# A change to a kernel

A Trainium2 kernel in Tile. Each change is traced through the code before it is run; then its result is given, and at the end why.

## The inputs

From the reference program:

~~~python
kernel_name = 'mk_xattn_ffn_d2_seqx_r4_43a457'
~~~

The reference program's inputs, by name, type and shape:

~~~text
x: float32 [16, 256, 256]
ctx_1024: float32 [16, 256, 256]
L0_xattn_igate_w: float32 [8, 768]
L0_xattn_igate_b: float32 [8]
L0_xattn_fgate_w: float32 [8, 768]
L0_xattn_fgate_b: float32 [8]
L0_xattn_ln_scale: float32 [256]
L0_ffn_gate_w: float32 [16, 256]
L0_ffn_Wg: float32 [16, 512, 256]
L0_ffn_Wu: float32 [16, 512, 256]
L0_ffn_Wd: float32 [16, 256, 512]
L0_ffn_Ws_g: float32 [512, 256]
L0_ffn_Ws_u: float32 [512, 256]
L0_ffn_Ws_d: float32 [256, 512]
L1_ffn_Wg: float32 [256, 8]
L1_ffn_bg: float32 [8]
L1_ffn_W1: float32 [8, 256, 1024]
L1_ffn_b1: float32 [8, 1024]
L1_ffn_W2: float32 [8, 1024, 256]
L1_ffn_b2: float32 [8, 256]
L1_ffn_gamma: float32 [256]
L1_ffn_beta: float32 [256]
~~~

## The kernel

This version passes the check below. Parts that the changes do not touch are left out, as marked.

~~~python
from contextlib import ExitStack
import concourse.bass as bass
import concourse.tile as tile
from concourse import mybir
from concourse.masks import make_identity
from concourse._compat import with_exitstack
F32 = mybir.dt.float32
U32 = mybir.dt.uint32
I32 = mybir.dt.int32
DRAM = bass.MemoryType.DRAM
AF = mybir.ActivationFunctionType
ALU = mybir.AluOpType
AX = mybir.AxisListType
PSUM = bass.MemoryType.PSUM
P = 128
B, S, D = 16, 256, 256
HB = B // 2
NT = B * S // P
NH, DH = 8, 32
E0, F0, CAP = 16, 512, 32
E1, H1 = 8, 1024
LN_EPS = 1e-5
CELL_EPS = 1e-6
BIG = 1e30
TT = 256
NJ = B * S * 2 // TT + E1 - 1
NE = -((E1 * (TT - 1) - B * S) // TT)
RS = B * S
XROWS = E1 * RS + E1 * TT
INIT = 512
XW = D + 2
PK_B1 = 2 * H1 + (H1 // P) * D
PK_B2 = PK_B1 + H1 // P
PK = PK_B2 + D
LOWEST = -3e38
@with_exitstack
def xattn_ffn_kernel(ctx: ExitStack, tc: tile.TileContext, ins, out: bass.AP):
    nc = tc.nc
    x_d, ctx_d, ctxT_d = ins["x"], ins["ctx"], ins["ctxT"]
    const = ctx.enter_context(tc.tile_pool(name="const", bufs=1))
    stat = ctx.enter_context(tc.tile_pool(name="stat", bufs=2))
    xs = const.tile([P, NT, D], F32, name="xs")
    x_v = x_d.rearrange("(n p) d -> p n d", p=P)
    for i in range(0, NT, 4):
        nc.sync.dma_start(xs[:, i : i + 4, :], x_v[:, i : i + 4, :])
    ident = const.tile([P, P], F32, name="ident")
    make_identity(nc, ident)
    zeros = const.tile([P, P], F32, name="zeros")
    nc.vector.memset(zeros, 0.0)
    causal = const.tile([P, 3, P], F32, name="causal")
    nc.vector.memset(causal, 1.0)
    for k in (0, 2):
        nc.gpsimd.affine_select(
            out=causal[:, k, :], in_=causal[:, k, :], pattern=[[1, P]], base=0,
            channel_multiplier=-1, compare_op=ALU.is_ge, fill=0.0,
        )
    ones = const.tile([P, S], F32, name="ones")
    nc.vector.memset(ones, 1.0)
    iota_s = const.tile([P, S], F32, name="iota_s")
    nc.gpsimd.iota(iota_s, pattern=[[1, S]], base=0, channel_multiplier=0,
                   allow_small_or_imprecise_dtypes=True)
    iota_p = const.tile([P, 2], F32, name="iota_p")
    nc.gpsimd.iota(iota_p, pattern=[[P, 2]], base=0, channel_multiplier=1,
                   allow_small_or_imprecise_dtypes=True)
    before_m = const.tile([P, P], F32, name="before_m")
    nc.vector.memset(before_m, 1.0)
    nc.gpsimd.affine_select(
        out=before_m, in_=before_m, pattern=[[1, P]], base=-1, channel_multiplier=-1,
        compare_op=ALU.is_ge, fill=0.0,
    )
    ones_m = const.tile([P, P], F32, name="ones_m")
    nc.vector.memset(ones_m, 1.0)
    idf = const.tile([P, NT], F32, name="idf")
    nc.gpsimd.iota(idf, pattern=[[P, NT]], base=0, channel_multiplier=1,
                   allow_small_or_imprecise_dtypes=True)
    dram = ctx.enter_context(tc.tile_pool(name="dram", bufs=1, space=DRAM))
    xg_d = dram.tile([XROWS, XW], F32, name="xg_d")
    acc_d = dram.tile([B * S + INIT, D], F32, name="acc_d")
    blank = const.tile([P, INIT // P, XW], F32, name="blank")
    nc.vector.memset(blank, 0.0)
    nc.gpsimd.iota(blank[:, :, D + 1], pattern=[[1, INIT // P]], base=B * S,
                   channel_multiplier=INIT // P, allow_small_or_imprecise_dtypes=True)
    def blank_rows(k, n):
        parts = XROWS // INIT
        for r in range(parts * k // n, parts * (k + 1) // n):
            nc.sync.dma_start(
                xg_d[r * INIT : (r + 1) * INIT, :].rearrange("(p j) c -> p (j c)", p=P),
                blank.rearrange("p j c -> p (j c)"),
            )
        if k == 0:
            nc.sync.dma_start(
                acc_d[B * S :, :].rearrange("(p j) d -> p j d", p=P), blank[:, :, 0:D]
            )
    def rsqrt(var, n, name):
        ve = stat.tile([P, n], F32, tag="rs_ve", name=f"{name}_ve")
        nc.vector.tensor_scalar(ve, var, LN_EPS, None, ALU.add)
        r = stat.tile([P, n], F32, tag="rs_r", name=f"{name}_r")
        nc.scalar.activation(r, ve, AF.Sqrt)
        nc.vector.reciprocal(r, r)
        t = stat.tile([P, n], F32, tag="rs_t", name=f"{name}_t")
        nc.vector.tensor_tensor(t, ve, r, ALU.mult)
        nc.vector.tensor_tensor(t, t, r, ALU.mult)
        nc.vector.tensor_scalar(t, t, -0.5, 1.5, ALU.mult, ALU.add)
        nc.vector.tensor_tensor(r, r, t, ALU.mult)
        return r
    def rsqrt_v(var, n, name, pool=None):
        ve = stat.tile([P, n], F32, tag="rv_ve", name=f"{name}_ve", padded_shape=[P, NT])
        nc.vector.tensor_scalar(ve, var, LN_EPS, None, ALU.add)
        hi = stat.tile([P, n], I32, tag="rv_hi", name=f"{name}_hi", padded_shape=[P, NT])
        nc.vector.tensor_scalar(hi, ve.bitcast(I32), 1, None, ALU.logical_shift_right)
        if pool is None:
            r = stat.tile([P, n], F32, tag="rv_r", name=f"{name}_r", padded_shape=[P, NT])
        else:
            r = pool.tile([P, n], F32, tag=f"rv_{name[:2]}", name=f"{name}_r", bufs=4)
        nc.vector.tensor_scalar(r.bitcast(I32), hi, -1.0, float(0x5F3759DF), ALU.mult, ALU.add)
        t = stat.tile([P, n], F32, tag="rv_t", name=f"{name}_t", padded_shape=[P, NT])
        for _ in range(3):
            nc.vector.scalar_tensor_tensor(t, r, -0.5, r, ALU.mult, ALU.mult)
            nc.vector.tensor_tensor(t, t, ve, ALU.mult)
            nc.vector.scalar_tensor_tensor(r, t, 1.5, r, ALU.add, ALU.mult)
        return r
    def stats(mv, i, src):
        st = stat.tile([P, 6], F32, tag="bnst", name="bnst", bufs=6)
        nc.vector.bn_stats(st, src)
        nc.vector.bn_aggr(mv[:, i, :], st)
    def new_mv(name):
        return stat.tile([P, NT, 2], F32, tag="mv", name=name)
    def normalize(dst, src, mv, r, i):
        nc.vector.tensor_scalar(dst, src, mv[:, i, 0:1], r[:, i : i + 1], ALU.subtract, ALU.mult)
    mv2 = new_mv("mv2")
    with ExitStack() as ph:
        wide = ph.enter_context(tc.tile_pool(name="a_wide", bufs=1))
        qT = wide.tile([P, 2, B, S], F32, name="qT")
        ctxT = wide.tile([P, 2, B, S], F32, name="ctxT")
        gw = wide.tile([P, 6, 2 * NH], F32, name="gw")
        gw4 = wide.tile([P, 4, 32], F32, name="gw4")
        gb = wide.tile([P, 1], F32, name="gb")
        lnsc = wide.tile([P, D], F32, name="lnsc")
# ... lines 139 to 149 left out
        cneg = wide.tile([P, P], F32, name="cneg")
# ... lines 151 to 154 left out
        bmk = wide.tile([P, 4, DH], F32, name="bmk")
# ... lines 156 to 164 left out
        La = wide.tile([P, B, P], F32, name="La")
        Rm = wide.tile([P, 4, P], F32, name="Rm")
# ... lines 167 to 178 left out
        w1T = wide.tile([P, P], F32, name="w1T")
        nmT = wide.tile([P, 2, P], F32, name="nmT")
        sel = wide.tile([P, 4, 32], F32, name="sel")
# ... lines 182 to 184 left out
        gq = wide.tile([P, P], F32, name="gq")
        with ExitStack() as pg:
            gp = pg.enter_context(tc.tile_pool(name="g_sb", bufs=1))
            qp = pg.enter_context(tc.tile_pool(name="g_q", bufs=3))
            ps_t = pg.enter_context(tc.tile_pool(name="g_pst", bufs=3, space=PSUM))
            ps_g = pg.enter_context(tc.tile_pool(name="g_psg", bufs=1, space=PSUM))
            for k in range(4):
                mv1 = gp.tile([P, 8, 2], F32, tag="mv1", name=f"mv1_{k}", bufs=2)
# ... lines 193 to 195 left out
                nr1 = gp.tile([P, 8], F32, tag="nr1", name=f"nr1_{k}", bufs=2)
                nc.vector.scalar_tensor_tensor(nr1, mv1[:, :, 0], -1.0, r1, ALU.mult, ALU.mult)
                for b in range(4 * k, 4 * k + 4):
                    q = qp.tile([P, 2, D], F32, tag="q", name=f"q_{b}")
# ... lines 200 to 203 left out
                    pt = ps_t.tile([P, 2, S], F32, tag="pt", name=f"pt_{b}")
# ... lines 205 to 211 left out
            gps = ps_g.tile([P, 2, 512], F32, name="gps")
# ... lines 213 to 222 left out
            gs = gp.tile([P, 4, S], F32, name="gs")
            nc.scalar.activation(gs.rearrange("p b s -> p (b s)"),
                                 gps.rearrange("p k c -> p (k c)"), AF.Identity, bias=gb)
            g_d = dram.tile([2, P, S], F32, name="g_d")
# ... lines 227 to 232 left out
            ig = gp.tile([P, S], F32, name="ig")
            fg = gp.tile([P, S], F32, name="fg")
            nc.sync.dma_start(fg, g_d[1])
            nc.sync.dma_start(ig, g_d[0])
            ef = gp.tile([P, S], F32, name="ef")
# ... lines 238 to 240 left out
            lf = gp.tile([P, S], F32, name="lf")
            nc.vector.scalar_tensor_tensor(lf, fg, 0.0, ef, ALU.min, ALU.subtract)
            cs = gp.tile([P, S], F32, name="cs")
            nc.vector.tensor_tensor_scan(cs, ones, lf, 0.0, ALU.mult, ALU.add)
            aa = gp.tile([P, S], F32, name="aa")
            nc.vector.tensor_tensor(aa, ig, cs, ALU.subtract)
            Mx = gp.tile([P, S], F32, name="Mx")
            nc.vector.tensor_tensor_scan(Mx, aa, aa, LOWEST, ALU.max, ALU.max)
            nM = gp.tile([P, S], F32, name="nM")
            nc.vector.tensor_scalar(nM, Mx, -1.0, None, ALU.mult)
            a_d = dram.tile([2, P, S], F32, name="a_d")
# ... lines 252 to 262 left out
            nm = gp.tile([P, S], F32, name="nm")
            nc.vector.tensor_tensor(nm, cs, Mx, ALU.add)
            w1 = gp.tile([P, P], F32, name="w1")
# ... lines 266 to 268 left out
            pw = ps_t.tile([P, 2, S], F32, tag="pt", name="pw1")
# ... lines 270 to 275 left out
        with ExitStack() as pa:
            dp = pa.enter_context(tc.tile_pool(name="at_d", bufs=2))
            cp = pa.enter_context(tc.tile_pool(name="at_c", bufs=3))
            sp = pa.enter_context(tc.tile_pool(name="at_s", bufs=2))
            hp = pa.enter_context(tc.tile_pool(name="at_h", bufs=3))
            np_ = pa.enter_context(tc.tile_pool(name="at_n", bufs=2))
            ps_a = pa.enter_context(tc.tile_pool(name="at_psa", bufs=2, space=PSUM))
            ps_q = pa.enter_context(tc.tile_pool(name="at_psq", bufs=2, space=PSUM))
            ps_m = pa.enter_context(tc.tile_pool(name="at_psm", bufs=2, space=PSUM))
            dts, cts, qks, hts, nss, cks, sts = {}, {}, {}, {}, {}, {}, {}
            zcs = [wide.tile([P, 2, 4, 32], F32, name=f"zc_{k}") for k in range(2)]
            for zc in zcs:
                nc.gpsimd.memset(zc, 0.0)
            def fetch(b):
                ck = cp.tile([P, 2, D], F32, tag="ck", name=f"ck_{b}")
                nc.sync.dma_start(ck, ctx_d[b].rearrange("(t p) d -> p t d", p=P))
                cks[b] = ck
            def state(b):
                ck, pairs = cks[b], slice(b * NH, (b + 1) * NH)
                v1 = sp.tile([P, 2, P + 4], F32, tag="v1", name=f"v1_{b}")
# ... lines 296 to 303 left out
                st = ps_m.tile([P, 2, 256], F32, tag="m", name=f"st_{b}")
# ... lines 305 to 307 left out
                gbc = ps_m.tile([P, 2, 256], F32, tag="m", name=f"gbc_{b}")
# ... lines 309 to 315 left out
                bd = sp.tile([P, 2, P], F32, tag="bd", name=f"bd_{b}")
# ... lines 317 to 327 left out
                qg = sp.tile([P, 2, P], F32, tag="qg", name=f"qg_{b}")
                nc.vector.tensor_tensor(qg, qT[:, :, b, P:S], gbc[:, :, 0:P], ALU.mult)
                sts[b] = bd, zc, qg
            def decay(b, u):
                if u == 0:
                    dts[b] = dp.tile([P, 4, 4, P], F32, tag="dt", name=f"dt_{b}")
                rows = slice(32 * u, 32 * u + 4 + B)
                ar = ps_a.tile([P, 4, P], F32, tag="ar", name=f"ar_{b}_{u}")
# ... lines 336 to 344 left out
            def scores(b):
                for p in range(2):
                    qk = ps_q.tile([P, 2, 4, P], F32, tag="qk", name=f"qk_{b}_{p}")
                    for u in range(4):
                        c, cols = u // 2, slice((u % 2) * P, (u % 2 + 1) * P)
                        for j in range(2):
                            rows = slice(DH * (2 * p + j), DH * (2 * p + j + 1))
                            nc.tensor.matmul(qk[:, j, u, :], ctxT[rows, c, b, cols],
                                             qT[rows, c, b, cols], start=True, stop=True)
                    qks[b, p] = qk
            def weigh(b):
                ct = dp.tile([P, 4, 4, P], F32, tag="ct", name=f"ct_{b}")
                for p in range(2):
                    two = slice(2 * p, 2 * p + 2)
                    nc.vector.scalar_tensor_tensor(
                        ct[:, two].rearrange("p j u s -> p (j u s)"),
                        qks.pop((b, p)).rearrange("p j u s -> p (j u s)"), DH ** -0.5,
                        dts[b][:, two].rearrange("p j u s -> p (j u s)"), ALU.mult, ALU.mult,
                    )
                cts[b] = ct
            def values(b):
                ct, ck = cts.pop(b), cks.pop(b)
                bd, zc, qg = sts.pop(b)
                hT = ps_m.tile([P, 2, S], F32, tag="m", name=f"hT_{b}")
# ... lines 369 to 383 left out
                hs = hp.tile([P, 2, S], F32, tag="hs", name=f"hs_{b}")
                nc.scalar.copy(hs, hT)
                hts[b] = hs
                ns = ps_m.tile([P, P], F32, tag="m", name=f"ns_{b}", padded_shape=[P, 512])
# ... lines 388 to 395 left out
                nb = hp.tile([P, P], F32, tag="nb", name=f"nb_{b}")
# ... lines 397 to 399 left out
            def finish(b):
                g = b // 4
                pt = ps_m.tile([P, 2, 2, P], F32, tag="m", name=f"ht_{b}")
                for th in range(2):
                    for c in range(2):
                        nc.tensor.transpose(pt[:, th, c, :], hts[b][:, c, th * P : (th + 1) * P],
                                            ident)
                pd = ps_m.tile([P, 4, 32], F32, tag="m", name=f"pd_{b}", padded_shape=[P, 16, 32])
                nc.tensor.transpose(pd.rearrange("p j i -> p (j i)"), nss.pop(b), ident)
                sums = pd[:, :, 0:4].rearrange("p j (c t) -> p t c j", c=2)
                nmb = nmT[:, :, b * NH : (b + 1) * NH].rearrange("p t (c j) -> p t c j", c=2)
                den = np_.tile([P, 2, 2, 4], F32, tag="den", name=f"den_{b}")
                for th in range(2):
                    nc.vector.tensor_tensor(den[:, th], sums[:, th], nmb[:, th], ALU.max)
                    nc.vector.scalar_tensor_tensor(den[:, th], sums[:, th], -1.0, den[:, th],
                                                   ALU.mult, ALU.max)
                nc.vector.tensor_scalar(den, den, CELL_EPS, None, ALU.add)
                nc.vector.reciprocal(den, den)
                if b % 4 == 0:
                    hhs[g] = (np_.tile([P, 8, D], F32, tag="hh", name=f"hh_{g}"),
                              np_.tile([P, 8, 2], F32, tag="mvh", name=f"mvh_{g}"))
                hh, mvh = hhs[g]
                i = 2 * (b % 4)
                nc.vector.tensor_tensor(
                    hh[:, i : i + 2, :].rearrange("p t (h e) -> p t h e", e=DH),
                    pt.rearrange("p t c (j e) -> p t (c j) e", e=DH),
                    den.rearrange("p t c j -> p t (c j)").unsqueeze(3).to_broadcast([P, 2, NH, DH]),
                    ALU.mult,
                )
                for k in (i, i + 1):
                    stats(mvh, k, hh[:, k, :])
                if b % 4 < 3:
                    return
                rh = rsqrt_v(mvh[:, :, 1], 8, f"rh_{g}")
                nrh = np_.tile([P, 8], F32, tag="nrh", name=f"nrh_{g}")
                nc.vector.scalar_tensor_tensor(nrh, mvh[:, :, 0], -1.0, rh, ALU.mult, ALU.mult)
                for bb in range(4):
                    two = slice(2 * bb, 2 * bb + 2)
                    tok = slice(8 * g + 2 * bb, 8 * g + 2 * bb + 2)
                    for k in (2 * bb, 2 * bb + 1):
                        nc.scalar.activation(hh[:, k, :], hh[:, k, :], AF.Identity,
                                             bias=nrh[:, k : k + 1], scale=rh[:, k : k + 1])
                    nc.gpsimd.tensor_tensor(
                        hh[:, two, :], hh[:, two, :], lnsc.unsqueeze(1).to_broadcast([P, 2, D]),
                        ALU.mult,
                    )
                    nc.gpsimd.tensor_tensor(xs[:, tok, :], xs[:, tok, :], hh[:, two, :], ALU.add)
                    for k in (0, 1):
                        i = 8 * g + 2 * bb + k
                        stats(mv2, i, xs[:, i, :])
            fetch(0)
            fetch(1)
# ... lines 452 to 473 left out
    h2_d = [dram.tile([HB * S, D], F32, name=f"h2_d{k}") for k in range(2)]
    x2_d = [dram.tile([HB * S, D], F32, name=f"x2_d{k}") for k in range(2)]
    acc_v = acc_d[0 : B * S, :].rearrange("(n p) d -> p n d", p=P)
    work = ctx.enter_context(ExitStack())
    work.enter_context(tc.manual_schedule(engines={mybir.EngineType.PE}))
    keep = work.enter_context(tc.tile_pool(name="keep", bufs=1, reuse_waits="tile"))
    big = work.enter_context(tc.tile_pool(name="big", bufs=3, reuse_waits="tile"))
    wp = work.enter_context(tc.tile_pool(name="e_w", bufs=2, reuse_waits="tile"))
    xp = work.enter_context(tc.tile_pool(name="e_x", bufs=3, reuse_waits="tile"))
    hid = work.enter_context(tc.tile_pool(name="e_hid", bufs=2, reuse_waits="tile"))
    cp = work.enter_context(tc.tile_pool(name="l_ctx", bufs=3, reuse_waits="tile"))
    qp = work.enter_context(tc.tile_pool(name="l_q", bufs=4, reuse_waits="tile"))
    tp = work.enter_context(tc.tile_pool(name="t_tmp", bufs=2, reuse_waits="tile"))
    sg = work.enter_context(tc.tile_pool(name="t_stage", bufs=3, reuse_waits="tile"))
    ps_t = work.enter_context(tc.tile_pool(name="pst", bufs=1, space=PSUM, reuse_waits="tile"))
    ps_m = work.enter_context(tc.tile_pool(name="psm", bufs=3, space=PSUM, reuse_waits="tile"))
    ps_o = work.enter_context(tc.tile_pool(name="pso", bufs=2, space=PSUM, reuse_waits="tile"))
    ps_a = work.enter_context(tc.tile_pool(name="psa", bufs=2, space=PSUM, reuse_waits="tile"))
    now, later = [0], {}
    def after(n, fn, *args):
        later.setdefault(now[0] + n, []).append((fn, args))
    def piece():
        now[0] += 1
        for fn, args in later.pop(now[0], []):
            fn(*args)
    r2s, nr2s = [], []
    for k in range(4):
        r2 = rsqrt_v(mv2[:, 8 * k : 8 * k + 8, 1], 8, f"r2_{k}", keep)
        nr2 = keep.tile([P, 8], F32, name=f"nr2_{k}")
        nc.vector.scalar_tensor_tensor(nr2, mv2[:, 8 * k : 8 * k + 8, 0], -1.0, r2,
                                       ALU.mult, ALU.mult)
        r2s.append(r2)
        nr2s.append(nr2)
    bmask = keep.tile([P, HB], F32, name="bmask")
    nc.vector.tensor_reduce(bmask, ident.rearrange("p (b e) -> p b e", e=E0), AX.X, ALU.add)
    jmask = keep.tile([P, 4], F32, name="jmask")
    nc.vector.tensor_tensor(jmask, bmask[:, 0:4], bmask[:, 4:8], ALU.add)
    gmask = keep.tile([P, 2, E0], F32, name="gmask")
    nc.vector.tensor_reduce(gmask, ident.rearrange("p (n j e) -> p n e j", n=2, j=4), AX.X,
                            ALU.add)
    base = keep.tile([P, 2], F32, name="base")
# ... lines 515 to 517 left out
    slot_i = [keep.tile([P, 2, E0], U32, name=f"slot_i{k}") for k in range(2)]
    slot_w = [keep.tile([P, 2, E0], F32, name=f"slot_w{k}") for k in range(2)]
    rwT = keep.tile([P, 2, 32], F32, name="rwT")
    nc.vector.memset(rwT, 0.0)
    nc.sync.dma_start(rwT[:, :, 0:E0], ins["gate_wT"].rearrange("(c p) e -> p c e", p=P))
    def new_h2T(k):
        t = big.tile([P, PK], F32, tag="big", name=f"h2T_{k}")
        return t[:, 0 : 4096].rearrange("p (g c k t) -> p g c k t", g=4, c=2, k=4)
    h2Ts = [new_h2T(0)]
    ws = big.tile([P, PK], F32, tag="big", name="ws")
# ... lines 528 to 532 left out
    nc.sync.dma_start(wsd, ins["Ws_dT"].rearrange("(c p) d -> p c d", p=P))
    h2Ts.append(new_h2T(1))
    wg = keep.tile([P, 2, E1], F32, name="wg1")
    bg = keep.tile([P, E1], F32, name="bg1")
    nc.sync.dma_start(wg, ins["Wg1"].rearrange("(c p) e -> p c e", p=P))
    nc.sync.dma_start(bg, ins["bg"].partition_broadcast(P))
    start = keep.tile([P, E1], F32, name="start")
    nc.vector.tensor_scalar(start, iota_s[:, 0:E1], float(RS), None, ALU.mult)
    lgs = {}
    def enter(g):
        h2 = hid.tile([P, 4, D], F32, tag="ht", name=f"h2_{g}", padded_shape=[P, 8, D])
        for k in range(4):
            i = 4 * g + k
            nc.scalar.activation(h2[:, k, :], xs[:, i, :], AF.Identity,
                                 bias=nr2s[i // 8][:, i % 8 : i % 8 + 1],
                                 scale=r2s[i // 8][:, i % 8 : i % 8 + 1])
        nc.sync.dma_start(
            h2_d[g // 4][(g % 4) * 512 : (g % 4 + 1) * 512, :]
            .rearrange("(k p) d -> p k d", p=P), h2,
        )
        for c in range(2):
            pt = ps_m.tile([P, 4, P], F32, tag="mm", name=f"h2t_{g}_{c}")
            for k in range(4):
                nc.tensor.transpose(pt[:, k, :], h2[:, k, c * P : (c + 1) * P], ident)
            if c == 0:
                nc.scalar.copy(h2Ts[g // 4][:, g % 4, c], pt)
            else:
                nc.vector.tensor_copy(h2Ts[g // 4][:, g % 4, c], pt)
    def logits(g):
        if g % 4 == 0:
            lgs[g // 4] = ps_t.tile([P, 512], F32, tag="pt", name=f"lg_{g // 4}")
        j = g % 4
        for c in range(2):
            nc.tensor.matmul(lgs[g // 4][32 * j : 32 * j + 32, :], rwT[:, c, :],
                             h2Ts[g // 4][:, j, c].rearrange("p k t -> p (k t)"),
                             start=(c == 0), stop=(c == 1))
        if j == 3:
            lgT = tp.tile([P, 4, P], F32, tag="nT", name=f"lgT_{g // 4}")
            nc.vector.tensor_copy(lgT.rearrange("p k t -> p (k t)"), lgs.pop(g // 4))
            after(1, choose_1, g // 4, lgT)
    def choose_1(hb, lgT):
        pl = ps_a.tile([P, 2, 2, 4, 32], F32, tag="pa", name=f"lt_{hb}")
# ... lines 575 to 578 left out
        lmax = tp.tile([P, 4, 4], F32, tag="lmax", name=f"lmax_{hb}", bufs=1)
        nc.vector.tensor_reduce(lmax, lg, AX.X, ALU.max)
        ex = qp.tile([P, 4, 4, E0], F32, tag="q3", name=f"ex_{hb}", padded_shape=[P, 8, 4, E0])
# ... lines 582 to 586 left out
        lsum = tp.tile([P, 4, 4], F32, tag="lsum", name=f"lsum_{hb}", bufs=1)
        nc.vector.tensor_reduce(lsum, ex, AX.X, ALU.add)
        nc.vector.reciprocal(lsum, lsum)
        scr = qp.tile([P, 2, 4, 2, E0], F32, tag="q3", name=f"scr_{hb}",
# ... lines 591 to 597 left out
    def choose_2(hb, scr):
        ps = ps_a.tile([P, 2, P], F32, tag="pa", name=f"scT_{hb}", padded_shape=[P, 4, P])
# ... lines 600 to 602 left out
        def fresh(name):
            return qp.tile([P, S], F32, tag="q3", name=name, padded_shape=[P, 2 * S])
        left = fresh(f"left_{hb}")
        nc.vector.tensor_copy(left, ps.rearrange("p t c -> p (t c)"))
        w = tp.tile([P, CAP], F32, tag="topw", name=f"topw_{hb}", bufs=1)
        iu = tp.tile([P, CAP], U32, tag="topu", name=f"topu_{hb}", bufs=1)
# ... lines 609 to 616 left out
        ix = tp.tile([P, CAP], F32, tag="topi", name=f"topi_{hb}", bufs=1)
        nc.vector.tensor_copy(ix, iu)
        by = qp.tile([P, 2, 4, CAP], F32, tag="q3", name=f"by_j_{hb}", padded_shape=[P, 4, 4, CAP])
# ... lines 620 to 625 left out
    def choose_3(hb, by):
        pq = ps_a.tile([P, 2, 2, E0], F32, tag="pa", name=f"slot_{hb}",
                       padded_shape=[P, 16, 2, E0])
        for k in range(2):
            nc.tensor.matmul(pq[:, k].rearrange("p n e -> p (n e)"),
                             by[:, k].rearrange("p j c -> p (j c)"),
                             gmask.rearrange("p n e -> p (n e)"), start=True, stop=True)
        at = tp.tile([P, 2, E0], F32, tag="at", name=f"at_{hb}", bufs=1)
        nc.vector.tensor_tensor(at, pq[:, 0], base.unsqueeze(2).to_broadcast([P, 2, E0]),
                                ALU.add)
        nc.vector.tensor_copy(slot_i[hb], at)
        nc.vector.tensor_copy(slot_w[hb], pq[:, 1])
    def shared(g):
        four = slice(4 * g, 4 * g + 4)
        h2T = h2Ts[g // 4][:, g % 4]
        ht = hid.tile([P, F0 // P, 512], F32, tag="ht", name=f"ht_s{g}")
        for f in range(F0 // P):
            fs = slice(f * P, (f + 1) * P)
            gp = ps_m.tile([P, 512], F32, tag="mm", name=f"g_s{g}_{f}")
            up = ps_m.tile([P, 512], F32, tag="mm", name=f"u_s{g}_{f}")
# ... lines 646 to 649 left out
            ge = hid.tile([P, 512], F32, tag="ge", name=f"ge_s{g}_{f}")
# ... lines 651 to 653 left out
        for n in range(0, 4, 2):
            o = ps_o.tile([P, 2, D], F32, tag="o", name=f"so_{g}_{n}")
# ... lines 656 to 668 left out
    def fetch0(hb, e):
        wgu = wp.tile([P, 4, F0], F32, tag="wgu", name=f"wgu_{hb}_{e}")
        nc.sync.dma_start(wgu, ins["WguT"][e].rearrange("p (k f) -> p k f", f=F0))
        wd = wp.tile([P, F0 // P, D], F32, tag="wd", name=f"wd_{hb}_{e}")
        nc.sync.dma_start(wd, ins["WdT"][e].rearrange("(c p) d -> p c d", p=P))
        x = xp.tile([P, 2, D], F32, tag="x", name=f"x_{hb}_{e}", padded_shape=[P, 2, XW])
# ... lines 675 to 682 left out
    def turn(name, x):
        pt = ps_t.tile([P, 2, 2, P], F32, tag="pt", name=f"xt_{name}")
        for c in range(2):
            for n in range(2):
                nc.tensor.transpose(pt[:, c, n, :], x[:, n, c * P : (c + 1) * P], ident)
        xT = xp.tile([P, 2, TT], F32, tag="xT", name=f"xT_{name}")
        nc.vector.tensor_copy(xT, pt.rearrange("p c n t -> p c (n t)"))
        return xT
    def up0(hb, e, w, xT):
        ht = hid.tile([P, F0 // P, 512], F32, tag="ht", name=f"ht_{hb}_{e}")
        for f in range(F0 // P):
            fs = slice(f * P, (f + 1) * P)
            gu = ps_m.tile([P, 2, TT], F32, tag="mm", name=f"gu_{hb}_{e}_{f}")
            for k in range(2):
# ... lines 697 to 699 left out
            ge = hid.tile([P, 512], F32, tag="ge", name=f"ge_{hb}_{e}_{f}")
            nc.scalar.activation(ge[:, 0:TT], gu[:, 0, :], AF.Gelu)
            nc.vector.tensor_tensor(ht[:, f, 0:TT], ge[:, 0:TT], gu[:, 1, :], ALU.mult)
            if f % 2:
                piece()
        return ht
    def down0(hb, e, w, ht):
        o = ps_o.tile([P, 2, D], F32, tag="o", name=f"eo_{hb}_{e}")
# ... lines 708 to 711 left out
        res = xp.tile([P, 2, D], F32, tag="res", name=f"res_{hb}_{e}")
        pair = []
        for n in range(2):
            nc.scalar.activation(res[:, n, :], o[:, n, :], AF.Copy,
                                 scale=slot_w[hb][:, n, e : e + 1])
        for n in range(2):
            put = nc.gpsimd.indirect_dma_start(
                out=x2_d[hb][:, :],
                out_offset=bass.IndirectOffsetOnAxis(ap=slot_i[hb][:, n, e : e + 1], axis=0),
                in_=res[:, n, :], in_offset=None, compute_op=ALU.add,
            )
            for other in pair:
                tc.declare_no_dep(put.ins, other, reason="rows of distinct tokens")
            pair.append(put.ins)
        piece()
    run = start
    early_loads, early_adds, late_rows, late_sums = [], [], [], []
    def scaled(mv, name):
        r = rsqrt_v(mv[:, :, 1], 4, name, tp)
        nr = tp.tile([P, 4], F32, tag="nr", name=f"n{name}", bufs=4)
        nc.vector.scalar_tensor_tensor(nr, mv[:, :, 0], -1.0, r, ALU.mult, ALU.mult)
        return r, nr
    def attend_1(p, gaps):
        four = slice(4 * p, 4 * p + 4)
        nc.sync.dma_start(
            xs[:, four, :],
            x2_d[p // 4][(p % 4) * 512 : (p % 4 + 1) * 512, :].rearrange("(k q) d -> q k d", q=P),
        )
        sms = []
        for b in (2 * p, 2 * p + 1):
            kT = cp.tile([P, 2, S], F32, tag="kT", name=f"kT_{b}")
            nc.sync.dma_start(kT, ctxT_d[b].rearrange("(c p) s -> p c s", p=P))
            kk = ps_a.tile([P, 4, P], F32, tag="pa", name=f"kk_{b}")
            kkr = kk.rearrange("p k t -> p (k t)")
            for c in range(2):
                nc.tensor.matmul(kkr[:, 0:256], kT[:, c, 0:P], kT[:, c, :],
                                 start=(c == 0), stop=(c == 1))
            for c in range(2):
                nc.tensor.matmul(kkr[:, 256:384], kT[:, c, P:S], kT[:, c, P:S],
                                 start=(c == 0), stop=(c == 1))
            sm = cp.tile([P, 3, P], F32, tag="sm", name=f"sm_{b}")
            nc.vector.tensor_tensor(sm, kk[:, 0:3, :], causal, ALU.mult)
            sms.append(sm)
        mv = tp.tile([P, 4, 2], F32, tag="mv3", name=f"mv3_{p}")
        for k in range(4):
            stats(mv, k, xs[:, 4 * p + k, :])
        r, nr = scaled(mv, f"r3_{p}")
        qs = []
        for m in range(2):
            q = qp.tile([P, 2, D], F32, tag="q3", name=f"q3_{2 * p + m}")
            for th in range(2):
                k = 2 * m + th
                nc.scalar.activation(q[:, th, :], xs[:, 4 * p + k, :], AF.Identity,
                                     bias=nr[:, k : k + 1], scale=r[:, k : k + 1])
            qs.append(q)
        after(gaps[0], attend_2, p, gaps[1:], sms, qs)
    def attend_2(p, gaps, sms, qs):
        for m in range(2):
            sm, q = sms[m], qs[m]
            pp = ps_a.tile([P, 2, D], F32, tag="pa", name=f"pp_{2 * p + m}")
            nc.tensor.matmul(pp[:, 0, :], sm[:, 0, :], q[:, 0, :], start=True, stop=True)
            nc.tensor.matmul(pp[:, 1, :], sm[:, 1, :], q[:, 0, :], start=True, stop=False)
            nc.tensor.matmul(pp[:, 1, :], sm[:, 2, :], q[:, 1, :], start=False, stop=True)
            nc.vector.tensor_tensor(q, q, pp, ALU.add)
            two = slice(4 * p + 2 * m, 4 * p + 2 * m + 2)
            nc.gpsimd.tensor_tensor(xs[:, two, :], xs[:, two, :], q, ALU.add)
        mv = tp.tile([P, 4, 2], F32, tag="mv4", name=f"mv4_{p}")
        for k in range(4):
            stats(mv, k, xs[:, 4 * p + k, :])
        r, nr = scaled(mv, f"r4_{p}")
        sts = []
        for m in range(2):
            b = 2 * p + m
            st = sg.tile([P, 2, 2, XW], F32, tag="st", name=f"st_{b}")
            for th in range(2):
                k = 2 * m + th
                nc.scalar.activation(st[:, th, 0, 0:D], xs[:, 4 * p + k, :], AF.Identity,
                                     bias=nr[:, k : k + 1], scale=r[:, k : k + 1])
            put = nc.sync.dma_start(acc_v[:, 2 * b : 2 * b + 2, :], st[:, :, 0, 0:D])
            if b >= HB:
                late_sums.append(put.ins)
                for add in early_adds:
                    tc.declare_no_dep(put.ins, add, reason="sums of the other half")
            nc.gpsimd.tensor_copy(
                st[:, :, :, D + 1],
                idf[:, 2 * b : 2 * b + 2].unsqueeze(2).to_broadcast([P, 2, 2])
            )
            nc.gpsimd.tensor_copy(st[:, :, 1, 0:D], st[:, :, 0, 0:D])
            sts.append(st)
        after(gaps[0], attend_3, p, gaps[1:], sts)
    def attend_3(p, gaps, sts):
        nTs = []
        for m in range(2):
            pt = ps_a.tile([P, 2, 2, P], F32, tag="pa", name=f"nt_{2 * p + m}")
            for c in range(2):
                for th in range(2):
                    nc.tensor.transpose(
                        pt[:, c, th, :], sts[m][:, th, 0, c * P : (c + 1) * P], ident
                    )
            nT = tp.tile([P, 2, 2, P], F32, tag="nT", name=f"nT_{2 * p + m}")
            nc.scalar.copy(nT, pt)
            nTs.append(nT)
        after(gaps[0], attend_4, p, gaps[1:], sts, nTs)
    def attend_4(p, gaps, sts, nTs):
        lps = ps_a.tile([P, 4, E1], F32, tag="pa", name=f"lps_{p}", padded_shape=[P, 64, E1])
# ... lines 817 to 820 left out
        lg = tp.tile([P, 4, E1], F32, tag="lg", name=f"lg1_{p}")
        nc.vector.tensor_tensor(lg, lps, bg.unsqueeze(1).to_broadcast([P, 4, E1]), ALU.add)
        top = tp.tile([P, 4, 8], F32, tag="top", name=f"top_{p}")
        tiu = tp.tile([P, 4, 8], U32, tag="tiu", name=f"tiu_{p}")
# ... lines 825 to 827 left out
        tif = tp.tile([P, 4, 2], F32, tag="tif", name=f"tif_{p}")
        nc.vector.tensor_copy(tif, tiu[:, :, 0:2])
        oh = tp.tile([P, 4, 2, E1], F32, tag="oh", name=f"oh_{p}")
        nc.vector.tensor_tensor(
            oh, iota_s[:, 0:E1].unsqueeze(1).unsqueeze(1).to_broadcast([P, 4, 2, E1]),
            tif.unsqueeze(3).to_broadcast([P, 4, 2, E1]), ALU.is_equal,
        )
        ms = tp.tile([P, 9, E1], F32, tag="ms", name=f"ms_{p}")
# ... lines 836 to 839 left out
        df = tp.tile([P, 4], F32, tag="df", name=f"df_{p}")
        nc.vector.tensor_tensor(df, top[:, :, 0], top[:, :, 1], ALU.subtract)
        nc.scalar.activation(df, df, AF.Tanh, scale=0.5)
# ... lines 843 to 847 left out
    def attend_5(p, sts, oh, ms):
        nonlocal run
        rk = ps_a.tile([P, 5, E1], F32, tag="pa", name=f"rk_{p}", padded_shape=[P, 64, E1])
# ... lines 851 to 854 left out
        pos = tp.tile([P, 4, E1], F32, tag="pos", name=f"pos_{p}")
        nc.vector.tensor_tensor(pos, rk[:, 0:4], run.unsqueeze(1).to_broadcast([P, 4, E1]),
                                ALU.add)
        nxt = tp.tile([P, E1], F32, tag="run", name=f"run_{p}")
# ... lines 859 to 861 left out
        slot = tp.tile([P, 4, 2], F32, tag="slot", name=f"slot1_{p}")
        nc.vector.tensor_reduce(slot, oh, AX.X, ALU.add)
        slu = tp.tile([P, 4, 2], U32, tag="slu", name=f"slu_{p}", bufs=3)
# ... lines 865 to 882 left out
    tabs = [keep.tile([P, 2, n], I32, name=f"tab{n}") for n in (NE, NJ - NE)]
    known = [0]
    cnt = keep.tile([P, E1], F32, name="cnt")
    done = keep.tile([P, E1 + 1], F32, name="done")
    def table(half):
        whole, n, to = half == 0, (NE, NJ - NE)[half], tabs[half]
        nc.vector.tensor_tensor(cnt, run, start, ALU.subtract)
        full = tp.tile([P, RS // TT], F32, name=f"full{half}", bufs=1)
# ... lines 891 to 893 left out
        cmp = tp.tile([P, E1, RS // TT], F32, tag="cmp", name=f"cmp{half}", bufs=1)
# ... lines 895 to 898 left out
        tiles = tp.tile([P, E1], F32, name=f"tiles{half}", bufs=1)
        nc.vector.tensor_reduce(tiles, cmp, AX.X, ALU.add)
        step = tiles
        if not whole:
            nc.vector.tensor_tensor(tiles, tiles, done[:, 0:E1], ALU.subtract)
            step = tp.tile([P, E1], F32, name="step", bufs=1)
            nc.vector.tensor_tensor(step, tiles, done[:, 0:E1], ALU.add)
            nc.vector.tensor_tensor(step, step, done[:, 1 : E1 + 1], ALU.subtract)
        upto = tp.tile([P, E1], F32, name=f"upto{half}", bufs=1)
        nc.vector.tensor_tensor_scan(upto, ones[:, 0:E1], tiles, 0.0, ALU.mult, ALU.add)
        behind = tp.tile([P, n, E1], F32, tag="behind", name=f"behind{half}", bufs=1,
# ... lines 910 to 914 left out
        eid = tp.tile([P, n], F32, name=f"eid{half}", bufs=1)
# ... lines 916 to 919 left out
        first = tp.tile([P, n], F32, name=f"first{half}", bufs=1)
# ... lines 921 to 933 left out
    def fetch1(j):
# ... lines 935 to 942 left out
        x = xp.tile([P, 2, XW], F32, tag="x", name=f"x_{j}")
        load = nc.sync.dma_start(x, xg_d[bass.ds(r, TT), :].rearrange("(h p) c -> p h c", p=P))
        if j < NE:
            early_loads.append(load.ins)
            for put in late_rows:
                tc.declare_no_dep(load.ins, put, reason="rows of the other half")
        w = big.tile([P, PK], F32, tag="big", name=f"w_{j}")
        nc.sync.dma_start(w, ins["experts"][bass.ds(e * P, P), :])
        xw = tp.tile([P, 2], F32, tag="xw", name=f"xw_{j}", bufs=4)
        nc.vector.tensor_copy(xw, x[:, :, D])
        idu = tp.tile([P, 2], U32, tag="idu", name=f"idu_{j}", bufs=4)
        nc.vector.tensor_copy(idu, x[:, :, D + 1])
        return x, (w, xw, idu)
    def up1(j, w, xT):
        w = w[0]
        ht = hid.tile([P, H1 // P, TT], F32, tag="ht", name=f"h_{j}")
        for k in range(H1 // P):
            u = ps_m.tile([P, TT], F32, tag="mm", name=f"u_{j}_{k}", padded_shape=[P, 512])
            for c in range(2):
# ... lines 962 to 964 left out
                )
            nc.scalar.activation(ht[:, k, :], u, AF.Gelu, bias=w[:, PK_B1 + k : PK_B1 + k + 1])
            if k % 4 == 3:
                piece()
        return ht
    def down1(j, w, ht):
        w, xw, idu = w
        y = ps_o.tile([P, 2, D], F32, tag="o", name=f"y_{j}")
        for h in range(2):
# ... lines 974 to 980 left out
        yo = xp.tile([P, 2, D], F32, tag="res", name=f"yo_{j}")
        nc.vector.tensor_tensor(
            yo, y, w[:, PK_B2:PK].unsqueeze(1).to_broadcast([P, 2, D]), ALU.add
        )
        for h in range(2):
            nc.vector.tensor_scalar(yo[:, h, :], yo[:, h, :], xw[:, h : h + 1], None, ALU.mult)
        pair = []
        for h in range(2):
            put = nc.gpsimd.indirect_dma_start(
                out=acc_d[:, :],
                out_offset=bass.IndirectOffsetOnAxis(ap=idu[:, h : h + 1], axis=0),
                in_=yo[:, h, :], in_offset=None, compute_op=ALU.add,
            )
            for other in pair:
                tc.declare_no_dep(put.ins, other, reason="rows of distinct tokens")
            pair.append(put.ins)
            if j < NE:
                early_adds.append(put.ins)
                for store in late_sums:
                    tc.declare_no_dep(put.ins, store, reason="sums of the other half")
    AHEAD = 2
    jobs = [(0, hb, e) for hb in range(2) for e in range(E0)] + [(1, j) for j in range(NJ)]
    got, xTs, pending = {}, {}, None
    def fetch(k):
        if k < len(jobs) and k not in got and (jobs[k][0] == 0 or jobs[k][1] < known[0]):
            got[k] = fetch0(*jobs[k][1:]) if jobs[k][0] == 0 else fetch1(*jobs[k][1:])
    def turn_of(k):
        if k in got and k not in xTs:
            xTs[k] = turn(f"{k}", got[k][0])
    def finish_job():
        nonlocal pending
        if pending is not None:
            kind, args = pending
            (down1 if kind else down0)(*args)
        pending = None
    def job(k):
        nonlocal pending
        kind, args = jobs[k][0], jobs[k][1:]
        for n in range(1, AHEAD + 1):
            fetch(k + n)
        turn_of(k)
        after(2, turn_of, k + 1)
        w = got.pop(k)[1]
        ht = (up1 if kind else up0)(*args, w, xTs.pop(k))
        finish_job()
        pending = kind, (*args, w, ht)
    for g in range(4):
        enter(g)
        if g:
            logits(g - 1)
    after(1, logits, 3)
    for g in range(4):
        after(3, enter, g + 4)
        after(4, logits, g + 4)
        shared(g)
    for k in range(AHEAD):
# ... lines 1037 to 1039 left out
    for g in range(4, 8):
        shared(g)
        if g == 4:
            finish_job()
            for p in range(4):
                after(6 + 12 * p, attend_1, p, (4, 4, 2, 3))
    for k in range(E0, 2 * E0):
        job(k)
    for p in range(4):
        after(5 + 5 * p, attend_1, p + 4, (3, 3, 1, 2))
# ... lines 1050 to 1052 left out
    work.close()
    with ExitStack() as ph:
        keep = ph.enter_context(tc.tile_pool(name="f_keep", bufs=1))
        gam = keep.tile([P, D], F32, name="gam")
        bet = keep.tile([P, D], F32, name="bet")
        nc.sync.dma_start(gam, ins["gamma"].partition_broadcast(P))
        nc.sync.dma_start(bet, ins["beta"].partition_broadcast(P))
        out_v = out.rearrange("(n p) d -> p n d", p=P)
        fin = ph.enter_context(tc.tile_pool(name="f_fin", bufs=4))
        for n in range(0, NT, 4):
            four = slice(n, n + 4)
            a = fin.tile([P, 4, D], F32, tag="a", name=f"a_{n}")
            nc.sync.dma_start(a, acc_v[:, four, :])
            mv5 = fin.tile([P, 4, 2], F32, tag="mv5", name=f"mv5_{n}")
            for i in range(4):
                stats(mv5, i, a[:, i, :])
            r5 = rsqrt(mv5[:, :, 1], 4, f"r5_{n}")
            for i in range(4):
                normalize(a[:, i, :], a[:, i, :], mv5, r5, i)
            nc.vector.tensor_tensor(
                a, a, gam.unsqueeze(1).to_broadcast([P, 4, D]), ALU.mult
            )
            nc.gpsimd.tensor_tensor(xs[:, four, :], xs[:, four, :],
                                    bet.unsqueeze(1).to_broadcast([P, 4, D]), ALU.add)
            nc.gpsimd.tensor_tensor(xs[:, four, :], xs[:, four, :], a, ALU.add)
            nc.sync.dma_start(out_v[:, four, :], xs[:, four, :])
def kernel(**inputs):
    import numpy as np
    import concourse.bacc as bacc
    from concourse.bass_utils import run_bass_kernel_spmd
    a = {k: np.asarray(v) for k, v in inputs.items()}
    L0, L1 = "L0_xattn_", "L1_ffn_"
    arrays = {
        "x": a["x"].reshape(B * S, D),
        "ctx": a["ctx_1024"],
        "ctxT": a["ctx_1024"].transpose(0, 2, 1),
        "gates_wT": np.concatenate([a[L0 + "igate_w"], a[L0 + "fgate_w"]], 0).T,
        "gates_b": np.concatenate([a[L0 + "igate_b"], a[L0 + "fgate_b"]], 0),
        "ln_scale": a[L0 + "ln_scale"],
        "gate_wT": a["L0_ffn_gate_w"].T,
        "WguT": np.stack([a["L0_ffn_Wg"], a["L0_ffn_Wu"]], 1).transpose(0, 3, 1, 2)
        .reshape(E0, 2, P, 2, F0).transpose(0, 2, 3, 1, 4).reshape(E0, P, 4 * F0),
        "WdT": a["L0_ffn_Wd"].transpose(0, 2, 1),
        "Ws_gT": a["L0_ffn_Ws_g"].T,
        "Ws_uT": a["L0_ffn_Ws_u"].T,
        "Ws_dT": a["L0_ffn_Ws_d"].T,
        "Wg1": a[L1 + "Wg"],
        "bg": a[L1 + "bg"],
        "experts": np.concatenate([
            a[L1 + "W1"].reshape(E1, 2, P, H1).transpose(0, 2, 1, 3).reshape(E1, P, 2 * H1),
            a[L1 + "W2"].reshape(E1, H1 // P, P, D).transpose(0, 2, 1, 3).reshape(E1, P, -1),
            a[L1 + "b1"].reshape(E1, H1 // P, P).transpose(0, 2, 1),
            np.broadcast_to(a[L1 + "b2"][:, None, :], (E1, P, D)),
        ], 2).reshape(E1 * P, PK),
        "gamma": a[L1 + "gamma"],
        "beta": a[L1 + "beta"],
    }
    nc = bacc.Bacc("TRN2", target_bir_lowering=False, num_devices=1)
    feed, ins = {}, {}
    for name, v in arrays.items():
        v = np.ascontiguousarray(v)
        feed[f"in_{name}"] = v
        ins[name] = nc.dram_tensor(f"in_{name}", v.shape, mybir.dt.from_np(v.dtype),
                                   kind="ExternalInput").ap()
    out = nc.dram_tensor("out", (B * S, D), F32, kind="ExternalOutput").ap()
    with tile.TileContext(nc) as tc:
        xattn_ffn_kernel(tc, ins, out)
    r = run_bass_kernel_spmd(nc, [feed], core_ids=[0])
    return r.results[0]["out"].reshape(B, S, D)
~~~

## The check

Each version is built for the chip and then run in the instruction-level simulator with its race detector on. The run must end, and the outputs must be finite and agree with the reference within bounds. A version can fail by a data race, a semaphore race, a deadlock, NaN or inf, wrong values, a read of memory that it has not written, or a refusal by the build. The simulator fills memory that was never written with NaN and refuses most reads of bytes that still belong to an earlier tile. Tile gives a tile its slot at its first write; tiles of one tag take their slots in the order in which the code first writes them, while other ready work may be reordered; a deadlock over slots is found when the kernel is built.

## Change 1, to the kernel above

~~~diff
--- before.py
+++ after.py
@@ -75,7 +75,7 @@
                    allow_small_or_imprecise_dtypes=True)
     dram = ctx.enter_context(tc.tile_pool(name="dram", bufs=1, space=DRAM))
     xg_d = dram.tile([XROWS, XW], F32, name="xg_d")
-    acc_d = dram.tile([B * S + INIT, D], F32, name="acc_d")
+    acc_d = dram.tile([B * S + INIT, 2 * D], F32, name="acc_d")
     blank = const.tile([P, INIT // P, XW], F32, name="blank")
     nc.vector.memset(blank, 0.0)
     nc.gpsimd.iota(blank[:, :, D + 1], pattern=[[1, INIT // P]], base=B * S,
@@ -88,9 +88,11 @@
                 blank.rearrange("p j c -> p (j c)"),
             )
         if k == 0:
-            nc.sync.dma_start(
-                acc_d[B * S :, :].rearrange("(p j) d -> p j d", p=P), blank[:, :, 0:D]
-            )
+            for c in range(2):
+                nc.sync.dma_start(
+                    acc_d[B * S :, c * D : (c + 1) * D].rearrange("(p j) d -> p j d", p=P),
+                    blank[:, :, 0:D],
+                )
     def rsqrt(var, n, name):
         ve = stat.tile([P, n], F32, tag="rs_ve", name=f"{name}_ve")
         nc.vector.tensor_scalar(ve, var, LN_EPS, None, ALU.add)
@@ -473,7 +475,7 @@
             finish(B - 1)
     h2_d = [dram.tile([HB * S, D], F32, name=f"h2_d{k}") for k in range(2)]
     x2_d = [dram.tile([HB * S, D], F32, name=f"x2_d{k}") for k in range(2)]
-    acc_v = acc_d[0 : B * S, :].rearrange("(n p) d -> p n d", p=P)
+    acc_v = acc_d[0 : B * S, :].rearrange("(n p) (c d) -> p n c d", p=P, c=2)
     work = ctx.enter_context(ExitStack())
     work.enter_context(tc.manual_schedule(engines={mybir.EngineType.PE}))
     keep = work.enter_context(tc.tile_pool(name="keep", bufs=1, reuse_waits="tile"))
@@ -536,6 +538,10 @@
     bg = keep.tile([P, E1], F32, name="bg1")
     nc.sync.dma_start(wg, ins["Wg1"].rearrange("(c p) e -> p c e", p=P))
     nc.sync.dma_start(bg, ins["bg"].partition_broadcast(P))
+    gam = keep.tile([P, D], F32, name="gam")
+    bet = keep.tile([P, D], F32, name="bet")
+    nc.sync.dma_start(gam, ins["gamma"].partition_broadcast(P))
+    nc.sync.dma_start(bet, ins["beta"].partition_broadcast(P))
     start = keep.tile([P, E1], F32, name="start")
     nc.vector.tensor_scalar(start, iota_s[:, 0:E1], float(RS), None, ALU.mult)
     lgs = {}
@@ -765,6 +771,16 @@
                                      bias=nr[:, k : k + 1], scale=r[:, k : k + 1])
             qs.append(q)
         after(gaps[0], attend_2, p, gaps[1:], sms, qs)
+    def sum_rows(p, put):
+        if p >= 4:
+            late_sums.append(put.ins)
+            for add in early_adds:
+                tc.declare_no_dep(put.ins, add, reason="sums of the other half")
+    def early(j, acc):
+        if j < NE:
+            early_adds.append(acc.ins)
+            for store in late_sums:
+                tc.declare_no_dep(acc.ins, store, reason="sums of the other half")
     def attend_2(p, gaps, sms, qs):
         for m in range(2):
             sm, q = sms[m], qs[m]
@@ -787,17 +803,19 @@
                 k = 2 * m + th
                 nc.scalar.activation(st[:, th, 0, 0:D], xs[:, 4 * p + k, :], AF.Identity,
                                      bias=nr[:, k : k + 1], scale=r[:, k : k + 1])
-            put = nc.sync.dma_start(acc_v[:, 2 * b : 2 * b + 2, :], st[:, :, 0, 0:D])
-            if b >= HB:
-                late_sums.append(put.ins)
-                for add in early_adds:
-                    tc.declare_no_dep(put.ins, add, reason="sums of the other half")
+            sum_rows(p, nc.sync.dma_start(acc_v[:, 2 * b : 2 * b + 2, 0, :], st[:, :, 0, 0:D]))
             nc.gpsimd.tensor_copy(
                 st[:, :, :, D + 1],
                 idf[:, 2 * b : 2 * b + 2].unsqueeze(2).to_broadcast([P, 2, 2])
             )
             nc.gpsimd.tensor_copy(st[:, :, 1, 0:D], st[:, :, 0, 0:D])
             sts.append(st)
+        for m in range(2):
+            two = slice(4 * p + 2 * m, 4 * p + 2 * m + 2)
+            nc.vector.tensor_tensor(xs[:, two, :], xs[:, two, :],
+                                    bet.unsqueeze(1).to_broadcast([P, 2, D]), ALU.add)
+        four = slice(4 * p, 4 * p + 4)
+        sum_rows(p, nc.sync.dma_start(acc_v[:, four, 1, :], xs[:, four, :]))
         after(gaps[0], attend_3, p, gaps[1:], sts)
     def attend_3(p, gaps, sts):
         nTs = []
@@ -982,22 +1000,53 @@
         nc.vector.tensor_tensor(
             yo, y, w[:, PK_B2:PK].unsqueeze(1).to_broadcast([P, 2, D]), ALU.add
         )
+        sums = sums_of.pop(j)
         for h in range(2):
-            nc.vector.tensor_scalar(yo[:, h, :], yo[:, h, :], xw[:, h : h + 1], None, ALU.mult)
+            nc.vector.scalar_tensor_tensor(
+                sums[:, h, 0, :], yo[:, h, :], xw[:, h : h + 1], sums[:, h, 0, :],
+                ALU.mult, ALU.add,
+            )
         pair = []
         for h in range(2):
             put = nc.gpsimd.indirect_dma_start(
                 out=acc_d[:, :],
                 out_offset=bass.IndirectOffsetOnAxis(ap=idu[:, h : h + 1], axis=0),
-                in_=yo[:, h, :], in_offset=None, compute_op=ALU.add,
+                in_=sums[:, h].rearrange("p c d -> p (c d)"), in_offset=None,
             )
             for other in pair:
                 tc.declare_no_dep(put.ins, other, reason="rows of distinct tokens")
             pair.append(put.ins)
-            if j < NE:
-                early_adds.append(put.ins)
-                for store in late_sums:
-                    tc.declare_no_dep(put.ins, store, reason="sums of the other half")
+            early(j, put)
+        mv = tp.tile([P, 2, 2], F32, tag="mv5", name=f"mv5_{j}")
+        for h in range(2):
+            stats(mv, h, sums[:, h, 0, :])
+        r = rsqrt_v(mv[:, :, 1], 2, f"r5_{j}", tp)
+        nr = tp.tile([P, 2], F32, tag="nr5", name=f"nr5_{j}")
+        nc.vector.scalar_tensor_tensor(nr, mv[:, :, 0], -1.0, r, ALU.mult, ALU.mult)
+        for h in range(2):
+            nc.scalar.activation(yo[:, h, :], sums[:, h, 0, :], AF.Identity,
+                                 bias=nr[:, h : h + 1], scale=r[:, h : h + 1])
+        nc.vector.tensor_tensor(yo, yo, gam.unsqueeze(1).to_broadcast([P, 2, D]), ALU.mult)
+        nc.vector.tensor_tensor(yo, yo, sums[:, :, 1, :], ALU.add)
+        pair = []
+        for h in range(2):
+            put = nc.gpsimd.indirect_dma_start(
+                out=out[:, :],
+                out_offset=bass.IndirectOffsetOnAxis(ap=idu[:, h : h + 1], axis=0),
+                in_=yo[:, h, :], in_offset=None, bounds_check=B * S - 1, oob_is_err=False,
+            )
+            for other in pair:
+                tc.declare_no_dep(put.ins, other, reason="rows of distinct tokens")
+            pair.append(put.ins)
+    sums_of = {}
+    def fetch_sums(j, idu):
+        sums = xp.tile([P, 2, 2, D], F32, tag="sums", name=f"sums_{j}", bufs=2)
+        for h in range(2):
+            early(j, nc.gpsimd.indirect_dma_start(
+                out=sums[:, h].rearrange("p c d -> p (c d)"), out_offset=None, in_=acc_d[:, :],
+                in_offset=bass.IndirectOffsetOnAxis(ap=idu[:, h : h + 1], axis=0),
+            ))
+        sums_of[j] = sums
     AHEAD = 2
     jobs = [(0, hb, e) for hb in range(2) for e in range(E0)] + [(1, j) for j in range(NJ)]
     got, xTs, pending = {}, {}, None
@@ -1024,6 +1073,8 @@
         ht = (up1 if kind else up0)(*args, w, xTs.pop(k))
         finish_job()
         pending = kind, (*args, w, ht)
+        if kind:
+            fetch_sums(*args, w[2])
     for g in range(4):
         enter(g)
         if g:
@@ -1046,36 +1097,10 @@
     for k in range(E0, 2 * E0):
         job(k)
     for p in range(4):
-        after(5 + 5 * p, attend_1, p + 4, (3, 3, 1, 2))
+        after(7 + 5 * p, attend_1, p + 4, (3, 3, 1, 2))
     for k in range(2 * E0, len(jobs)):
         job(k)
     finish_job()
-    work.close()
-    with ExitStack() as ph:
-        keep = ph.enter_context(tc.tile_pool(name="f_keep", bufs=1))
-        gam = keep.tile([P, D], F32, name="gam")
-        bet = keep.tile([P, D], F32, name="bet")
-        nc.sync.dma_start(gam, ins["gamma"].partition_broadcast(P))
-        nc.sync.dma_start(bet, ins["beta"].partition_broadcast(P))
-        out_v = out.rearrange("(n p) d -> p n d", p=P)
-        fin = ph.enter_context(tc.tile_pool(name="f_fin", bufs=4))
-        for n in range(0, NT, 4):
-            four = slice(n, n + 4)
-            a = fin.tile([P, 4, D], F32, tag="a", name=f"a_{n}")
-            nc.sync.dma_start(a, acc_v[:, four, :])
-            mv5 = fin.tile([P, 4, 2], F32, tag="mv5", name=f"mv5_{n}")
-            for i in range(4):
-                stats(mv5, i, a[:, i, :])
-            r5 = rsqrt(mv5[:, :, 1], 4, f"r5_{n}")
-            for i in range(4):
-                normalize(a[:, i, :], a[:, i, :], mv5, r5, i)
-            nc.vector.tensor_tensor(
-                a, a, gam.unsqueeze(1).to_broadcast([P, 4, D]), ALU.mult
-            )
-            nc.gpsimd.tensor_tensor(xs[:, four, :], xs[:, four, :],
-                                    bet.unsqueeze(1).to_broadcast([P, 4, D]), ALU.add)
-            nc.gpsimd.tensor_tensor(xs[:, four, :], xs[:, four, :], a, ALU.add)
-            nc.sync.dma_start(out_v[:, four, :], xs[:, four, :])
 def kernel(**inputs):
     import numpy as np
     import concourse.bacc as bacc
~~~

### Trace

1. Hunks in order.
   - `acc_d` becomes `[B * S + INIT, 2 * D]`.
   - `blank_rows` zeroes both column halves of its tail.
   - `acc_v` gains an axis `c`.
   - `gam` and `bet` move into the `keep` pool, which lives with the expert pools.
   - `sum_rows` and `early` are helpers that declare no-dependency pairs.
   - `attend_2` stores the normalised rows to half 0. It then adds `bet` to `xs` and stores that to half 1.
   - `down1` adds into `sums`, scatters it to `acc_d`, normalises, and scatters to `out`. New tags in `tp` are `mv5`, `rv_r5` and `nr5`.
   - `fetch_sums` gathers into tag `sums` of `xp`, bufs=2.
   - `job` calls `fetch_sums` after `finish_job`.
   - The `attend_1` offset goes from 5 to 7.
   - The final pass, with `f_keep` and `f_fin`, is removed.

2. Shapes. `acc_v[:, 2b:2b+2, 0, :]` is [128,2,256], as is `st[:, :, 0, 0:D]`. `acc_v[:, four, 1, :]` is [128,4,256], as is `xs[:, four, :]`. `sums[:, h]` flattened is 512 wide, equal to a row of `acc_d`. These agree.

3. Are all gathered rows written first? Token rows get half 0 and half 1 from `attend_2`, over p = 0..7. Tail rows 4096..4607 get zeros in both halves from the loop `for c in range(2)`. Blank ids are 4096 + j + 4p, so they stay inside 4608 rows. Both halves are covered.

4. Does a token lose an expert's addition, now that the scatter no longer accumulates? In `job(j+1)`, `finish_job()` emits `down1(j)` with its scatter to `acc_d`, and only then comes `fetch_sums(j+1)`. For j = 0, the prior pending job is `down0`, so the gather reads the initial sums. In the middle, j = 20 gathers after scatter 19. At j = 38, the final `finish_job()` closes the last tile. Gathers and scatters use the whole `acc_d` with a runtime index, and Tile orders such overlapping accesses. Within one tile all tokens belong to one expert, so no id repeats among real rows. The addition survives.

5. Do the declarations remove a needed order? NE = -((8·255 - 4096)//256) = 9, and NJ = 32 + 7 = 39. The first 2048 tokens yield 4096 entries, with at most 255 left over per expert, so at least nine full tiles exist. Tiles 0..8 name tokens of the first half only, if the partly unseen `table` selects those as its `NE` count indicates. `sum_rows` records only p ≥ 4, which are tokens 2048 and up. Declared pairs touch disjoint rows. No pair between two early gathers or scatters is declared, except the two `h` scatters of one tile.

6. Is `out` final? A token is written by both its experts' tiles. The later tile's `sums` holds the earlier contribution, so its row is complete. The writes both cover `out[:, :]`, so the overlap is visible to dependency tracking. Blank ids exceed 4095 and fall to `bounds_check=B * S - 1, oob_is_err=False`. A blank row normalises zeros with variance + 1e-5, so it stays finite.

7. Is `xs` damaged by the `bet` add? `st` is produced from `xs` earlier in `attend_2`, and the statistics too. The next printed reader of these rows is the half-1 store, written after the add. The removed pass also added `bet` to `xs`, so the sum is the same. The new vector operands are all in SBUF, with one PSUM input left in `yo, y`; legal.

8. Does the later offset starve the fetches? The last `attend_1` fires at 7 + 15 = 22 and its stages end at 22 + 3 + 3 + 1 + 2 = 31. `up1` gives two pieces per job. The number in `down1` lies in left-out lines, so the exact margin before job 8 cannot be formed. No finding.

9. Slots for `sums`: tile 0 is written in job 0 and last read by `down1(0)` in job 1, before tile 1 is gathered. Two slots suffice. `res`, `mv5`, `nr5` and `rv_r5` are local to `down1`. No cycle over slots follows.

10. Does SBUF hold the growth? `gam` and `bet` add 2·1024 = 2048 B per partition. `sums` is 2·2·256·4 = 4096 B, times 2 = 8192 B. All of it sits beside the expert pools. The removed `f_keep` and `f_fin` opened after `work.close()`, so they free nothing at this peak. Sizes below are rounded to 32 B per partition.
    - `const`: `xs` 32768, `ident` 512, `zeros` 512, `causal` 1536, `ones` 1024, `iota_s` 1024, `iota_p` 32, `before_m` 512, `ones_m` 512, `idf` 128, `blank` 4128: 42688.
    - `stat`: `rv_*` 1024, `bnst` 192, `mv` 512: 1728. The `rs_*` tags vanish.
    - `keep`: 1824 old + 2048 = 3872.
    - `big`: PK = 2048 + 2048 + 8 + 256 = 4360, so 17440·3 = 52320.
    - `e_w`: (8192 + 4096)·2 = 24576.
    - `e_x`: (2080 + 2048 + 2048)·3 = 18528, + 8192 = 26720.
    - `e_hid`: 8192·2 + 2048·2 = 20480.
    - `l_ctx`: (2048 + 1536)·3 = 10752.
    - `l_q`: 2048·4 = 8192.
    - `t_stage`: 4128·3 = 12384.

11. `t_tmp`: `nT` 4096; `behind` 30·8·4 = 960; `ms` 576; `oh` 512; `cmp` 512; `lg`, `top`, `tiu` and `pos` 256 each; the remaining printed small tags 2432. That is 10112, plus new `mv5` 64, `rv_r5` 128, `nr5` 64: 10368.

12. Running sum: 42688 + 1728 + 3872 = 48288; + 52320 = 100608; + 24576 = 125184; + 26720 = 151904; + 20480 = 172384; + 10752 = 183136; + 8192 = 191328; + 12384 = 203712; + 10368 = 214080 B. The Trainium skill's SBUF page gives 224 KiB per partition less 16 KiB of descriptor scratch, about 208 KiB, or 212992 B. The sum is over by 1088 B. Without the rounding it is 213188 B, still 196 B over. Any tile in a left-out line would only add.

13. Check against the passing code: 214080 - 2048 - 8192 - 256 + 192 (for `rs_*`) = 203776 B, which fits with 9216 B free. The growth of 10304 B exceeds that room, so the passing version does not contradict the count. The page's figure is approximate and the excess small, which leaves doubt.

14. Weighing: the order of gather, scatter and `out` writes holds, and the rows are initialised. The space excess would be met at build time, before any run and on every schedule. The forecast is a refusal for lack of SBUF space. Should it fit, the riskiest access is the gather in `fetch_sums`, closed by `finish_job()` standing before it.

Verdict before the run: the build refuses it (chance of passing: 30 in 100).

### Result

The version was refused by the build.

~~~text
ValueError: Not enough space for pool "t_stage" with 12.09375 kb per partition, max_allocated=0 in MemoryType.SB. There was 10.875 kb per partition left
  Pool allocated at kernel.py:489
  line 1144, in kernel: xattn_ffn_kernel(tc, ins, out)
~~~

## Trying a fix

Steps 10 to 13 found this: `t_stage` asks for 12.09375 kb, exactly 4128·3 = 12384 B, and 10.875 kb remain, a shortage of 1248 B. The change's second `sums` slot takes 4096 B, and step 9 shows that tiles need it only one after another.

~~~diff
--- before.py
+++ after.py
@@ -1041,5 +1041,5 @@
     sums_of = {}
     def fetch_sums(j, idu):
-        sums = xp.tile([P, 2, 2, D], F32, tag="sums", name=f"sums_{j}", bufs=2)
+        sums = xp.tile([P, 2, 2, D], F32, tag="sums", name=f"sums_{j}", bufs=1)
         for h in range(2):
             early(j, nc.gpsimd.indirect_dma_start(
~~~

One slot fewer leaves 14.875 kb for the 12.09375 kb of `t_stage`, so 2.78125 kb stay free. `finish_job()` emits every reader of the old `sums` before the next gather, so the slot wait points backwards and closes no cycle. The risk lies in what the refusal hid: the ordering of runtime-indexed gathers and scatters on `acc_d`, the repeated writes to `out`, and the declared pairs. The trace supports these, so passing is more likely than not. Chance of passing: 70 in 100.

The patched version passed the check.

The run confirms that one `sums` slot brings the pools within the partition and that the patched version passes the simulator's check; it was not run on a chip. The patch cures the shortage. It gives up an overlap: the next tile's gather must now wait until `down1` has finished reading the old `sums`, its normalisation included. The pass covers the version as a whole and proves no other hunk alone.

## Why change 1 failed

The deciding rule is that pools open together must fit in one partition, each tag counted as its size times its `bufs`. The message states what `t_stage` asks for and what is left, and the Trainium skill's SBUF page gives about 208 KiB usable. Before the change, `gam`, `bet` and the final pass's `a` and `mv5` lived in `f_keep` and `f_fin`, opened only after `work.close()`. They never added to the expert pools, which fitted by themselves. The change opened 2048 B for `gam` and `bet`, 8192 B for `sums` and 256 B in `tp` beside them.

On a chip. The build refuses this version, so no program exists and nothing reaches a chip.

The trace in hindsight. Steps 10 to 12 decided it, and step 9 held for the repair: `down1` of one tile is emitted before the next tile's gather. Taking 208 KiB as the limit, the message puts 201856 B ahead of `t_stage`. The trace's pools before it sum to 201696 B, 160 B less, so its excess of 1088 B was really 1248 B. No printed line accounts for those 160 B. The claim that the `rs_*` tags vanish, in steps 10 and 13, rests on left-out lines, since the definition of `r1` is not printed. Step 5 leaned on the partly left-out `table`, and step 8 on left-out lines of `down1`. Step 9 calls `res` local to `down1`, but `down0` uses that tag too; each tile of it is used only within its own call, so the conclusion stands. The result settles the doubt of step 13 as far as the fit goes; the message does not print the limit itself. The ordering in steps 4 to 6 was first run in the patched version, which passed.

To carry over. When a closing phase is folded into a loop, add its new tiles times their `bufs` to all pools open at that point, in bytes. Count nothing as freed from pools that opened only after the others had closed.
